# Conditional four-stage network with routed experts, an adapter and per-batch weights

A Trainium2 kernel in raw Bass, and a series of changes to it. Each change is traced through the code, then its result is given.

Each engine has its own instruction stream, and semaphores alone order the streams. Many counters start with `CREDIT` = 2, so on those `finished(n)` = n + 3 means that item n is done and `reusable(n)` = n + 1 means that item n - 2 is done. In the third stage `unit(u)` multiplies eight batches by their own `wbot` weights into PSUM bank `6 + u % 2`, and `rest2_part`, a gpsimd add and `x3_part` move the sums into the slots of `x3s`. The last stage runs T3 = 38 expert tiles: each tile of `x3s` is split into a high and a low half in one of the four slots of `xs3`, and `gate_up3`, `silu`, `mul3`, `turn3`, `down3`, `rest3` and `result3` carry it to `osb`, from where the gpsimd queue stores it.

## The inputs

The reference program's inputs, by name, type and shape:

~~~text
x: float32 [128, 32, 128]
cond_8: float32 [128, 8]
L0_cond_skill_gate: float32 [8, 128, 512]
L0_cond_skill_up: float32 [8, 128, 512]
L0_cond_skill_down: float32 [8, 512, 128]
L0_cond_shared_gate: float32 [128, 512]
L0_cond_shared_up: float32 [128, 512]
L0_cond_shared_down: float32 [512, 128]
L1_cond_W_base: float32 [128, 128]
L1_cond_b_base: float32 [128]
L1_cond_As: float32 [8, 16, 128]
L1_cond_Bs: float32 [8, 128, 16]
L2_cond_weight: float32 [8, 128, 128]
L2_cond_mask: float32 [128, 128]
L2_cond_bias: float32 [128]
L3_cond_W_up: float32 [8, 256, 128]
L3_cond_b_up: float32 [8, 256]
L3_cond_W_gate: float32 [8, 256, 128]
L3_cond_b_gate: float32 [8, 256]
L3_cond_W_down: float32 [8, 128, 256]
L3_cond_b_down: float32 [8, 128]
~~~

## The kernel

This version passes the check below. Parts that the changes do not touch are left out, as marked.

~~~python
from contextlib import ExitStack
import numpy as np
import concourse.bass as bass
from concourse import mybir
ALU = mybir.AluOpType
ACT = mybir.ActivationFunctionType
AX_X = mybir.AxisListType.X
F32 = mybir.dt.float32
F32R = mybir.dt.float32r
BF16 = mybir.dt.bfloat16
I32 = mybir.dt.int32
POOL = (mybir.EngineType.Pool,)
PE = (mybir.EngineType.PE,)
DVE = (mybir.EngineType.DVE,)
P = 128
B, S, F = 128, 32, 128
E, I0, I3, R = 8, 512, 256, 16
TOPK, LAYERS = 2, 12
TB = P // S
TB_SHIFT = TB.bit_length() - 1
T0 = (B * TOPK + E * (TB - 1)) // TB
T3 = (B + E * (TB - 1)) // TB
N0, N3 = T0 * TB, T3 * TB
G = 16
NG = B // G
# ... lines 26 to 28 left out
ZC = 4
SC = S // ZC
LOADC = 4
CREDIT = 2
C_ID, C_U, C_ONE, C_B = 0, 128, 256, 384
C_DESC = 512
C_IOTA = C_DESC + E
C_T4 = C_IOTA + N0
C_ZC = C_T4 + 72
C_Y = C_ZC + ZC
C_Q = C_Y + 3
C_S = C_Q + TB
C_END = C_S + 1
W_PART = (0, 0, 1, 1, 0, 2)
Y_PART = (0, 1, 0, 1, 2, 0)
KY = E * len(W_PART)
HB = B // 2
OB = 512 // HB
U = 8
NU = B // U
def finished(n):
    return n + 1 + CREDIT
def reusable(n):
    return n + 1
# ... lines 53 to 69 left out
def build(nc, consts_d, cond_d, xt_d, w0_d, w1_d, cond_er_d, b1_d, w2_d, mask_d, condt_d, b2_d, w3_d, b3_d, out_d):
    z_d = nc.dram_tensor("layer0_slots", (N0 * S, F), F32, kind="Internal").ap()
    w2_split = nc.dram_tensor("layer2_weight_parts", (3, E, P, F), BF16, kind="Internal").ap()
    b3_split = nc.dram_tensor("layer3_bias_split", (2, P, E * B3 // P), F32, kind="Internal").ap()
    with ExitStack() as ctx:
        def sb(name, shape, dt=F32):
            return ctx.enter_context(nc.sbuf_tensor(name, shape, dt))
        def sem(name):
            return ctx.enter_context(nc.semaphore(name))
        SIZE_A, SIZE_B, SIZE_C, SIZE_D, SIZE_W = 98304, 32768, 16384, 24576, 24576
        SIZE_ALL = SIZE_A + SIZE_B + SIZE_C + SIZE_D + SIZE_W
        sb("arena", [P, SIZE_ALL // 4])
        A = nc.sbuf_base - SIZE_ALL
        RB = A + SIZE_A
        RC = RB + SIZE_B
        RD = RC + SIZE_C
        RW = RD + SIZE_D
        def at(name, offset, shape, dt=F32):
            return nc.alloc_sbuf_tensor_at(name, shape, dt, offset=offset)
# ... lines 89 to 106 left out
        x1 = at("x1", A + 2048, [P, 3, 512])
        x1h = at("x1_hi", A + 8192, [P, 3, 512], F32R)
        x1l = at("x1_lo", A + 14336, [P, 3, 512], F32R)
        hsh = at("adapter_hi", A + 20480, [P, 2, 512], F32R)
        hsl = at("adapter_lo", A + 24576, [P, 2, 512], F32R)
        gath = at("gathered", RB, [P, ZC, TOPK, SC * F])
        w2raw = at("w2_raw", RD, [P, E, F])
        w2p = at("w2_parts", RD + 4096, [P, 3, E, F], BF16)
        mask = at("mask", RD + 12288, [P, F])
        w1raw = at("w1_raw", RD + 12800, [P, 3 * F])
        er_raw = at("cond_er_raw", RD + 14336, [P, B])
        yraw = at("cond_t_raw", RD + 14848, [P, B])
        yp = at("cond_t_parts", RD + 15360, [P, 3, B], BF16)
        ysum = at("cond_t_sum", RD + 16128, [P, B])
        b3raw = at("b3_raw", RD + 16896, [P, E * B3 // P])
        b3h = at("b3_hi", RD + 17408, [P, E * B3 // P], F32R)
        b3l = at("b3_lo", RD + 17920, [P, E * B3 // P], F32R)
        wbot = [at(f"w_bot{i}", A + 65536 * i, [P, HB, 2, F], F32R) for i in range(2)]
        x3s = at("x3_slots", RD, [P, N3 + 2 * TB, S])
        rest2 = at("layer2_rest", RD + 20480, [P, 2, U, S])
        wstk = at("w2_stack", RW, [64 + KY, F // 2, F], BF16)
        x2hl = at("x2_hi_lo", RW + 16384, [P, 2, G, 2, S], F32R)
        w3 = at("w3_hi_lo", A, [P, E, 2, W3], F32R)
        b3 = at("b3_up_gate", A + 49152, [2, E, 2 * I3], F32R)
        b3d = at("b3_down", RW + 6144, [2, E, F], F32R)
        w3raw = at("w3_raw", RW, [P, 2, W3])
        RH = A + 65536
        st = at("silu_out", RH, [P, 2, I3])
        h3 = at("hidden3", RH + 2048, [P, 2, I3])
        h3h = at("hidden3_hi", RH + 4096, [P, 2, I3], F32R)
        h3l = at("hidden3_lo", RH + 6144, [P, 2, I3], F32R)
        xs3 = at("tile_x3", RH + 8192, [P, 4, 2, P], F32R)
        osb = at("tile_out3", RH + 12288, [P, 4, F])
        yres3 = at("tile_rest3", RH + 14336, [P, 2, F])
        kc = sb("constants", [P, C_END])
        kb = sb("constants_bf16", [P, 4 * P], BF16)
        ident = kc[:, C_ID:C_ID + P]
# ... lines 144 to 173 left out
        ps = ctx.enter_context(nc.psum_tensor("ps", [P, 8, 512], F32))
        def bank(n, width=512):
            return ps[:, n, 0:width]
        def gen_out(n):
            return F // 2 * (n % 2) + OB * (n % 16 // 2)
        def gen_bank(n):
            return 2 * (n // 2 % 3) + n % 2
        def gen_slot(n, k):
            return wbot[n // 16][:, :, k, gen_out(n):gen_out(n) + OB].rearrange("p b o -> p o b")
# ... lines 183 to 230 left out
        def _(sp):
# ... lines 232 to 242 left out
            with sp.Fori(0, E // 2) as i:
                for half in range(2):
                    e = 2 * i + half
                    sp.wait_ge(stage_free, e + 1)
                    if half == 1:
                        sp.wait_ge(ws_lo, 1)
                    sp.dma_start(stage[:, 1 - half, :], w0_d[bass.ds(e, 1)].rearrange("a p n -> p (a n)")).then_inc(
                        ld_w[1 - half], 16)
            sp.wait_ge(wx_lo, E)
            sp.wait_ge(sh_down, finished(NG * 4 - 1))
            for dst, src in ((w2raw[:, :, :], w2_d), (mask[:, :], mask_d), (w1raw[:, :], w1_d), (er_raw[:, :], cond_er_d),
                             (yraw[:, :], condt_d), (b3raw[:, :], b3_d)):
                sp.dma_start(dst, src).then_inc(ld_late, 16)
            with sp.Fori(0, T0 // 2) as i:
                sp.wait_ge(m_out, finished(2 * i + 1))
                for half in range(2):
                    sp.dma_start(z_d[bass.ds(2 * P * i + P * half, P), :],
                                 ysb[:, bass.ds(i % 2, 1), half, :].rearrange("p a n -> p (a n)")).then_inc(z_done, 16)
                sp.wait_ge(z_done, 16 * 2 * (i + 1))
                sp.sem_inc(z_free, 1)
# ... lines 263 to 265 left out
            sp.wait_ge(w2_split_done, 48)
            sp.wait_ge(m_down, finished(T0 - 1))
            for half in range(2):
                for n, k in enumerate(W_PART):
# ... lines 270 to 279 left out
                    sp.wait_ge(w3_lo, e - 1)
                sp.dma_start(w3raw[:, e % 2, :], w3_d[e]).then_inc(ld_w3[e % 2], 16)
                if e == 1:
                    rows = b3_split.rearrange("k p n -> k (p n)")
                    up_gate = E * 2 * I3
                    sp.dma_start(b3d[:, :, :].rearrange("p a b -> p (a b)").bitcast(F32), rows[:, up_gate:]).then_inc(b3_rows, 16)
                    sp.wait_ge(q_mm, NU // 2)
                    sp.dma_start(b3[:, :, :].rearrange("p a b -> p (a b)").bitcast(F32), rows[:, :up_gate]).then_inc(b3_rows, 16)
            with sp.Fori(0, T3 // 4) as i:
                for k in range(4):
                    sp.wait_ge(stored[k], 16 * (i + 1))
                    sp.sem_inc(out_free, 1)
            for k in range(T3 % 4):
                sp.wait_ge(stored[k], 16 * (T3 // 4 + 1))
        @block.gpsimd
        def _(pool):
            pool.sem_inc(m_up, CREDIT)
            pool.sem_inc(stage_free, CREDIT)
            for g in range(2, NG):
                pool.wait_ge(x_hi, g + 1)
                pool.wait_ge(x_lo, g)
                pool.tensor_tensor(xt[:, g * G:(g + 1) * G, 1, :], xraw[:, g * G:(g + 1) * G, :],
                                   xt[:, g * G:(g + 1) * G, 0, :].bitcast(F32), ALU.subtract).then_inc(x_lo, 1)
            with pool.Fori(0, E // 2) as i:
                for half in range(2):
                    e = 2 * i + half
                    pool.wait_ge(wx_hi, e + 1)
                    pool.tensor_tensor(wx[:, bass.ds(e, 1), 1, :].rearrange("p a n -> p (a n)"), stage[:, 1 - half, :],
                                       wx[:, bass.ds(e, 1), 0, :].rearrange("p a n -> p (a n)").bitcast(F32),
                                       ALU.subtract).then_inc(wx_lo, 1)
                    pool.wait_ge(wx_lo, e + 1)
                    pool.sem_inc(stage_free, 1)
            pool.wait_ge(tables, 2)
            pool.wait_ge(x_lo, NG)
            def bring(dst, src, table, i, used, ready):
                _, rows = nc.values_load_multi_w_load_instructions(
                    table[0:1, bass.ds(2 * TB * i, 2 * TB)], engines=POOL, min_val=0, max_val=B - 1,
                    skip_runtime_bounds_check_because="the table holds batches")
                for half in range(2):
                    pool.wait_ge(used, reusable(2 * i + half))
                    for q in range(TB):
                        last = pool.tensor_copy(dst[:, half, :, q, :],
                                                src[:, bass.ds(rows[TB * half + q], 1), :, :].rearrange("p a k s -> p (a k) s"))
                    last.then_inc(ready, 1)
            with pool.Fori(0, T0 // 2) as i:
                bring(xs, xt, batch0, i, m_up, m_xs)
            pool.wait_ge(z_done, 16 * T0)
            z_rows = z_d.rearrange("(n s) f -> n (s f)", s=SC)
            for c in range(ZC):
                for k in range(TOPK):
                    pool.indirect_dma_start(gath[:, c, k, :], None, z_rows,
                                            bass.IndirectOffsetOnAxis(ap=idx[:, c, k:k + 1], axis=0)).then_inc(ld_g[c], 16)
            for g in range(-2, NG):
                if g + 2 < NG:
                    n = g + 2
                    pool.wait_ge(l_x1h, n + 1)
                    pool.tensor_tensor(x1l[:, n % 3, :], x1[:, n % 3, :], x1h[:, n % 3, :].bitcast(F32), ALU.subtract).then_inc(l_x1l, 1)
                if 0 <= g + 1 < NG:
                    n = g + 1
                    pool.wait_ge(l_hsh, n + 1)
                    pool.tensor_tensor(hsl[:, n % 2, :], hs[:, :], hsh[:, n % 2, :].bitcast(F32), ALU.subtract).then_inc(l_hsl, 1)
            pool.wait_ge(b3_rows, 32)
            pool.wait_ge(w2_split_done, 48)
            pool.wait_ge(y_stk, 1)
            pool.wait_ge(er_done, 1)
            pool.wait_ge(w1_lo, 1)
            pool.memset(x3s[:, :, :], 0.0).then_inc(x3_clear, 1)
            def x2_lo_part(n):
                pool.wait_ge(x2_hi, n + 1)
                pool.tensor_tensor(x2hl[:, n % 2, :, 1, :], res[:, n * G:(n + 1) * G, :],
                                   x2hl[:, n % 2, :, 0, :].bitcast(F32), ALU.subtract).then_inc(x2_lo, 1)
            x2_lo_part(0)
            x2_lo_part(1)
            for u in range(NU):
                pool.wait_ge(q_rest, u + 1)
                pool.tensor_tensor(rest2[:, u % 2, :, :], rest2[:, u % 2, :, :], res[:, u * U:(u + 1) * U, :],
                                   ALU.add).then_inc(q_sum, 1)
                if u % 2 == 1 and u // 2 + 2 < NG:
                    x2_lo_part(u // 2 + 2)
            def store(i, k, last=False):
                t = 4 * i + k
                pool.wait_ge(e_out, finished(t))
                pool.wait_ge(row_set, t + 1)
                if not last:
                    pool.wait_ge(out_free, t + 2)
                    pool.tensor_copy(row_now[:, (k + 1) % 4:(k + 1) % 4 + 1], row3[:, bass.ds(t + 1, 1)]).then_inc(row_set, 1)
                pool.indirect_dma_start(out_d.rearrange("b s f -> (b s) f"),
                                        bass.IndirectOffsetOnAxis(ap=row_now[:, k:k + 1], axis=0),
                                        osb[:, k, :], None).then_inc(stored[k], 16)
            pool.tensor_copy(row_now[:, 0:1], row3[:, 0:1]).then_inc(row_set, 1)
            with pool.Fori(0, (T3 - 2) // 4) as i:
                for k in range(4):
                    store(i, k)
            store(T3 // 4, 0)
            store(T3 // 4, 1, last=True)
        @block.scalar
        def _(act):
            for s in (sh_gelu, m_rest):
                act.sem_inc(s, CREDIT)
            act.wait_ge(max_done, 1)
            act.activation(rt[:, 0, :], cond[:, :], ACT.Exp, bias=sc[:, 1:2]).then_inc(exp_done, 1)
            act.activation(sc[:, 7:8], kc[:, 0:1], ACT.Gelu_apprx_tanh)
            for g in range(NG):
                if g == 2:
                    act.wait_ge(ld_w[0], 16)
                    act.copy(ws[:, 0, :], stage[:, 0, :]).then_inc(ws_hi, 1)
                act.wait_ge(ld_x[g * LOADC // NG], 16)
                act.copy(xt[:, g * G:(g + 1) * G, 0, :], xraw[:, g * G:(g + 1) * G, :]).then_inc(x_hi, 1)
            def sh_gelu_chunk(n, c):
                act.wait_ge(sh_gate, n + 1)
                act.wait_ge(sh_mul, reusable(n))
                act.activation(gt[:, c % 2, :], bank(2 * (c % 2)), ACT.Gelu_apprx_tanh).then_inc(sh_gelu, 1)
            def sh_hi_chunk(n, c):
                act.wait_ge(sh_mul, finished(n))
                act.wait_ge(sh_down, reusable(n))
                act.copy(hh[:, c % 2, :], h[:, c % 2, :]).then_inc(sh_hi, 1)
            def expert_hi(e, buf, count):
                act.wait_ge(ld_w[buf], 16 * count)
                act.copy(wx[:, bass.ds(e, 1), 0, :].rearrange("p a n -> p (a n)"), stage[:, buf, :]).then_inc(wx_hi, 1)
            def sh_act(g, last, e, buf, count):
                for c in range(4):
                    if not (last and c == 3):
                        sh_gelu_chunk(4 * g + c + 1, (c + 1) % 4)
                    sh_hi_chunk(4 * g + c, c)
                    if c == 1 and e is not None:
                        expert_hi(e, buf, count)
# ... lines 406 to 411 left out
            def gelu(t, par):
                act.wait_ge(m_gate, t + 1)
                act.wait_ge(m_mul, reusable(t))
                act.activation(gt[:, par, :], bank(2 * par), ACT.Gelu_apprx_tanh).then_inc(m_gelu, 1)
            def hi(t, par):
                act.wait_ge(m_turn, finished(t))
                act.wait_ge(m_down, reusable(t))
                act.copy(hh[:, par, :], bank(4 + par)).then_inc(m_hi, 1)
            def rest(t, par):
                act.wait_ge(m_down, finished(t))
                act.wait_ge(m_out, reusable(t))
                act.copy(yres[:, par, :], ps[:, 6 + par, F:2 * F]).then_inc(m_rest, 1)
            gelu(0, 0)
            gelu(1, 1)
# ... lines 426 to 437 left out
            def mix_first(c):
                act.wait_ge(ld_g[c], 16 * TOPK)
                act.activation(gath[:, c, 0, :], gath[:, c, 0, :], ACT.Copy, scale=wt[:, 0:1]).then_inc(mix1, 1)
# ... lines 441 to 457 left out
            def x2_hi_part(n):
                act.copy(x2hl[:, n % 2, :, 0, :], res[:, n * G:(n + 1) * G, :]).then_inc(x2_hi, 1)
            def gen_hi_part(n):
                act.wait_ge(gen_mm, n + 1)
                act.copy(gen_slot(n, 0), bank(gen_bank(n)).rearrange("p (o b) -> p o b", o=OB)).then_inc(gen_hi, 1)
            def rest2_part(u):
                act.wait_ge(q_mm, u + 1)
                if u >= 2:
                    act.wait_ge(q_x3, u - 1)
                act.activation(rest2[:, u % 2, :, :], bank(6 + u % 2).rearrange("p (b k s) -> p b k s", k=2, s=S)[:, :, 1, :],
                               ACT.Identity, bias=b2[:, 0:1]).then_inc(q_rest, 1)
                if u % 2 == 1 and u // 2 + 2 < NG:
                    x2_hi_part(u // 2 + 2)
            act.wait_ge(l_x2, NG)
            act.wait_ge(l_hsl, NG)
            for n in range(2):
                x2_hi_part(n)
            for n in range(16):
                gen_hi_part(n)
            act.wait_ge(x3_clear, 1)
            for u in range(NU // 2):
                gen_hi_part(16 + 2 * u)
                gen_hi_part(17 + 2 * u)
                rest2_part(u)
            for e in range(E):
                rest2_part(NU // 2 + e)
                act.wait_ge(ld_w3[e % 2], 16 * (e // 2 + 1))
                act.copy(w3[:, e, 0, :], w3raw[:, e % 2, :]).then_inc(w3_hi, 1)
            act.activation(sc[:, 7:8], kc[:, 0:1], ACT.Silu)
            def x3_hi_part(t, k):
                act.copy(xs3[:, k, 0, :].rearrange("p (q s) -> p q s", s=S), x3s[:, bass.ds(t * TB, TB), :]).then_inc(e_xhi, 1)
            def silu(t, par):
                act.wait_ge(e_in, t + 1)
                act.wait_ge(e_mul, reusable(t))
                act.activation(st[:, par, :], bank(par, I3), ACT.Silu).then_inc(e_silu, 1)
            def hi3(t, par):
                act.wait_ge(e_turn, finished(t))
                act.wait_ge(e_down, reusable(t))
                act.copy(h3h[:, par, :], bank(2 + par, I3)).then_inc(e_hi, 1)
            def rest3(t, k):
                act.wait_ge(e_down, finished(t))
                act.wait_ge(e_out, reusable(t))
                act.copy(yres3[:, k % 2, :], ps[:, 4 + k, F:2 * F]).then_inc(e_rest, 1)
            act.wait_ge(q_x3, NU)
            for t in range(4):
                x3_hi_part(t, t)
            silu(0, 0)
            silu(1, 1)
            hi3(0, 0)
            with act.Fori(0, (T3 - 2) // 4) as i:
                for k in range(4):
                    silu(4 * i + k + 2, k % 2)
                    hi3(4 * i + k + 1, (k + 1) % 2)
                    x3_hi_part(4 * i + k + 4, k)
                    rest3(4 * i + k, k)
            hi3(T3 - 1, 1)
            rest3(T3 - 2, 0)
            rest3(T3 - 1, 1)
        @block.vector
        def _(dve):
            for s in (sh_mul, m_mul, sh_lo, m_lo, e_mul, e_lo, sh_out, m_out, e_out):
                dve.sem_inc(s, CREDIT)
            steps = [0]
            def step(ins):
                steps[0] += 1
                ins.then_inc(route, 1)
                dve.wait_ge(route, steps[0])
            dve.wait_ge(ld_c, 16 * 4)
            desc = kc[:, C_DESC:C_DESC + E]
            iota = kc[:, C_IOTA:C_IOTA + N0]
            step(dve.tensor_reduce(sc[:, 0:1], cond[:, :], AX_X, ALU.max))
            dve.tensor_scalar(sc[:, 1:2], sc[:, 0:1], -1.0, None, ALU.mult).then_inc(max_done, 1)
# ... lines 530 to 548 left out
            dve.wait_ge(ws_hi, 1)
            dve.tensor_tensor(ws[:, 1, :], stage[:, 0, :], ws[:, 0, :].bitcast(F32), ALU.subtract).then_inc(ws_lo, 1)
            for g in range(2):
                dve.wait_ge(x_hi, g + 1)
                dve.tensor_tensor(xt[:, g * G:(g + 1) * G, 1, :], xraw[:, g * G:(g + 1) * G, :],
                                  xt[:, g * G:(g + 1) * G, 0, :].bitcast(F32), ALU.subtract).then_inc(x_lo, 1)
            count = rc[:, 2 * E:4 * E].rearrange("p (l e) -> p l e", l=2)
            rank = rc[:, 0:2 * E].rearrange("p (l e) -> p l e", l=2)
            full = rt[:, 8:10, :]
            end = scan[:, 1, :, E:]
            def route_counts():
                dve.wait_ge(rank_done, 1)
                step(dve.tensor_copy(rc[:, :], bank(7, 4 * E)))
                step(dve.tensor_scalar(up4[:, :, :], count, float(TB - 1), None, ALU.add))
                step(dve.tensor_scalar(up4[:, :, :], up4[:, :, :], TB_SHIFT, TB_SHIFT, ALU.logical_shift_right, ALU.logical_shift_left))
                step(dve.tensor_copy(full, up4[:, :, :]))
            def route_ends():
                a, b = scan[:, 0, :, :], scan[:, 1, :, :]
                dve.wait_ge(pair_done, 3)
                step(dve.tensor_copy(a[:, :, E:], full))
                step(dve.tensor_tensor(b[:, :, E:], a[:, :, E:], a[:, :, E - 1:2 * E - 1], ALU.add))
                step(dve.tensor_tensor(a[:, :, E:], b[:, :, E:], b[:, :, E - 2:2 * E - 2], ALU.add))
                step(dve.tensor_tensor(b[:, :, E:], a[:, :, E:], a[:, :, E - 4:2 * E - 4], ALU.add))
                step(dve.tensor_tensor(slot[:, :, :], end, full, ALU.subtract))
                step(dve.tensor_tensor(rt[:, 10:12, :], slot[:, :, :], rank, ALU.add))
            def route_slots():
                step(dve.tensor_tensor(prod[:, 0, :], rt[:, 10, :], oh[:, 0, :], ALU.mult))
                step(dve.tensor_tensor(prod[:, 1, :], rt[:, 10, :], oh[:, 1, :], ALU.mult))
                step(dve.tensor_tensor(prod[:, 2, :], rt[:, 11, :], oh[:, 0, :], ALU.mult))
                step(dve.tensor_reduce(pos[:, :], prod[:, :, :], AX_X, ALU.add))
                step(dve.tensor_copy(pos3[:, :], pos[:, 2:3]))
                step(dve.tensor_scalar(sel0[:, :], iota, pos[:, 0:1], None, ALU.is_equal))
                dve.scalar_tensor_tensor(out=sel0[:, :], in0=iota, scalar=pos[:, 1:2], in1=sel0[:, :],
                                         op0=ALU.is_equal, op1=ALU.add).then_inc(sel_done, 1)
                dve.tensor_scalar(sel3[:, :], iota[:, 0:N3], pos[:, 2:3], None, ALU.is_equal).then_inc(sel_done, 1)
                dve.tensor_scalar(before3[:, :], iota[:, 0:N3], pos[:, 2:3], None, ALU.is_gt).then_inc(sel_done, 1)
            def route_experts():
                t4 = kc[0:1, C_T4:C_T4 + 72]
                for l, (n, table) in enumerate(((72, expert0), (40, expert3))):
                    step(dve.tensor_tensor(cmp_t[0:1, :, 0:n], t4[:, None, 0:n].to_broadcast([1, E, n]),
                                           end[0:1, l, :].unsqueeze(2).to_broadcast([1, E, n]), ALU.is_ge))
                    step(dve.tensor_reduce(tmp3[0:1, 0, 0:n], cmp_t[0:1, :, 0:n].rearrange("p e t -> p t e"), AX_X, ALU.add))
                    step(dve.tensor_scalar(table[:, :], tmp3[0:1, 0, 0:n], float(E - 1), None, ALU.min))
# ... lines 592 to 607 left out
            def sh_mul_chunk(n, c):
                dve.wait_ge(sh_up, n + 1)
                dve.wait_ge(sh_gelu, finished(n))
                dve.wait_ge(sh_lo, reusable(n))
                dve.tensor_tensor(h[:, c % 2, :], gt[:, c % 2, :], bank(2 * (c % 2) + 1), ALU.mult).then_inc(sh_mul, 1)
            def sh_lo_chunk(n, c):
                dve.wait_ge(sh_hi, n + 1)
                dve.tensor_tensor(hl[:, c % 2, :], h[:, c % 2, :], hh[:, c % 2, :].bitcast(F32), ALU.subtract).then_inc(sh_lo, 1)
            def sh_result(g):
                dve.wait_ge(sh_down, finished(4 * g + 3))
                cols = res[:, g * G:(g + 1) * G, :].rearrange("p b s -> p (b s)")
                dve.tensor_tensor(cols, bank(4 + g % 2), xraw[:, g * G:(g + 1) * G, :].rearrange("p b s -> p (b s)"),
                                  ALU.add).then_inc(sh_out, 1)
# ... lines 621 to 646 left out
            def mul(t, par):
                dve.wait_ge(m_up, finished(t))
                dve.wait_ge(m_gelu, t + 1)
                dve.wait_ge(m_turn, reusable(t))
                dve.tensor_tensor(h[:, par, :], gt[:, par, :], bank(2 * par + 1), ALU.mult).then_inc(m_mul, 1)
            def lo(t, par):
                dve.wait_ge(m_hi, t + 1)
                dve.tensor_tensor(hl[:, par, :], bank(4 + par), hh[:, par, :].bitcast(F32), ALU.subtract).then_inc(m_lo, 1)
            def result(i, par):
                t = 2 * i + par
                dve.wait_ge(m_rest, finished(t))
                dve.tensor_tensor(ysb[:, bass.ds(i % 2, 1), par, :].rearrange("p a n -> p (a n)"), yres[:, par, :],
                                  bank(6 + par, F), ALU.add).then_inc(m_out, 1)
# ... lines 660 to 673 left out
            def late_step(ins):
                lates[0] += 1
                ins.then_inc(late, 1)
                dve.wait_ge(late, lates[0])
            dve.wait_ge(ld_late, 16 * 6)
            dve.tensor_scalar(er[:, :], er_raw[:, :], 2.0, None, ALU.mult).then_inc(er_done, 1)
            dve.wait_ge(w1_hi, 1)
            dve.tensor_tensor(w1[:, 1, :], w1raw[:, :], w1[:, 0, :].bitcast(F32), ALU.subtract).then_inc(w1_lo, 1)
            late_step(dve.tensor_tensor(w2raw[:, :, :], w2raw[:, :, :], mask[:, None, :].to_broadcast([P, E, F]), ALU.mult))
            for k in range(3):
# ... lines 684 to 698 left out
            dve.wait_ge(b3_hi, 1)
            dve.tensor_tensor(b3l[:, :], b3raw[:, :], b3h[:, :].bitcast(F32), ALU.subtract).then_inc(b3_lo, 1)
            def mix(c):
                dve.wait_ge(mix1, c + 1)
                dve.scalar_tensor_tensor(out=gath[:, c, 0, :], in0=gath[:, c, 1, :], scalar=wt[:, 1:2],
                                         in1=gath[:, c, 0, :], op0=ALU.mult, op1=ALU.add).then_inc(mix2, 1)
            def cols(g):
                return res[:, :, 4 * g:4 * g + 4].rearrange("p b s -> p s b")
            def grp(ap):
                return ap.rearrange("p (s b) -> p s b", s=4)
# ... lines 709 to 728 left out
            def gen_lo_part(n):
                dve.wait_ge(gen_hi, n + 1)
                dve.tensor_tensor(gen_slot(n, 1), bank(gen_bank(n)).rearrange("p (o b) -> p o b", o=OB),
                                  gen_slot(n, 0).bitcast(F32), ALU.subtract).then_inc(gen_lo, 1)
            def x3_part(u, slots):
                dve.wait_ge(q_sum, u + 1)
                for j in range(U):
                    last = dve.tensor_tensor(x3s[:, bass.ds(slots[j], 1), :].rearrange("p a s -> p (a s)"),
                                             ps[:, 6 + u % 2, 2 * j * S:(2 * j + 1) * S], rest2[:, u % 2, j, :], ALU.add)
                last.then_inc(q_x3, 1)
            def slots_of(n):
                _, slots = nc.values_load_multi_w_load_instructions(
                    slot3[0:1, n * G:(n + 1) * G], engines=DVE, min_val=0, max_val=N3 - 1,
                    skip_runtime_bounds_check_because="the table holds slots")
                return slots
# ... lines 744 to 750 left out
                    if u % 2 == 1:
                        slots = slots_of(u // 2)
                    x3_part(u - 1, slots[(u - 1) % 2 * U:])
            for e in range(E):
                u = NU // 2 - 1 + e
                if u % 2 == 0:
                    slots = slots_of(u // 2)
                x3_part(u, slots[u % 2 * U:])
                dve.wait_ge(w3_hi, e + 1)
                dve.tensor_tensor(w3[:, e, 1, :], w3raw[:, e % 2, :], w3[:, e, 0, :].bitcast(F32), ALU.subtract).then_inc(w3_lo, 1)
            x3_part(NU - 1, slots[U:])
            def mul3(t, par):
                dve.wait_ge(e_silu, t + 1)
                dve.wait_ge(e_turn, reusable(t))
                dve.tensor_tensor(h3[:, par, :], st[:, par, :], ps[:, par, I3:2 * I3], ALU.mult).then_inc(e_mul, 1)
            def lo3(t, par):
                dve.wait_ge(e_hi, t + 1)
                dve.tensor_tensor(h3l[:, par, :], bank(2 + par, I3), h3h[:, par, :].bitcast(F32), ALU.subtract).then_inc(e_lo, 1)
            def x3_lo_part(t, k):
                dve.wait_ge(e_xhi, t + 1)
                dve.tensor_tensor(xs3[:, k, 1, :].rearrange("p (q s) -> p q s", s=S), x3s[:, bass.ds(t * TB, TB), :],
                                  xs3[:, k, 0, :].rearrange("p (q s) -> p q s", s=S).bitcast(F32), ALU.subtract).then_inc(e_xlo, 1)
            def result3(t, k):
                dve.wait_ge(e_rest, t + 1)
                dve.tensor_tensor(osb[:, k, :], yres3[:, k % 2, :], bank(4 + k, F), ALU.add).then_inc(e_out, 1)
            for t in range(4):
                x3_lo_part(t, t)
            mul3(0, 0)
            mul3(1, 1)
            lo3(0, 0)
            with dve.Fori(0, (T3 - 2) // 4) as i:
                for k in range(4):
                    mul3(4 * i + k + 2, k % 2)
                    lo3(4 * i + k + 1, (k + 1) % 2)
                    x3_lo_part(4 * i + k + 4, k)
                    dve.wait_ge(out_free, 4 * i + k + 1)
                    result3(4 * i + k, k)
            lo3(T3 - 1, 1)
            for t in (T3 - 2, T3 - 1):
                dve.wait_ge(out_free, t + 1)
                result3(t, t % 4)
        @block.tensor
        def _(pe):
            for s in (sh_down, m_turn, m_down, e_turn, e_down):
                pe.sem_inc(s, CREDIT)
            def split_product(out, w, m, start=True, stop=True):
                for n, (a, b) in enumerate(((0, 0), (0, 1), (1, 0))):
                    last = pe.matmul(out, w[a], m[b], start=start and n == 0, stop=stop and n == 2)
                return last
            pe.wait_ge(pair_done, 2)
            pe.wait_ge(route, 1)
            pe.matmul(ps[:, 7, 0:2 * E], before, pair[:, :], start=True, stop=True)
            pe.matmul(ps[:, 7, 2 * E:4 * E], ones, pair[:, :], start=True, stop=True).then_inc(rank_done, 1)
            def sh_in(g, n, c):
                if c == 0:
                    pe.wait_ge(x_lo, g + 1)
                pe.wait_ge(sh_mul, reusable(n))
                m = [xt[:, bass.ds(g * G, G), k, :] for k in range(2)]
                for what, sem_ in ((0, sh_gate), (1, sh_up)):
                    w = [ws[:, k, what * I0 + c * P:what * I0 + (c + 1) * P] for k in range(2)]
                    out = bank(2 * (c % 2) + what).rearrange("p (b s) -> p b s", s=S)
                    split_product(out, w, m).then_inc(sem_, 1)
            def sh_down_(g, par, n, c):
                if c == 0:
                    pe.wait_ge(sh_out, reusable(g))
                pe.wait_ge(sh_lo, finished(n))
                w = [ws[:, k, 2 * I0 + c * P:2 * I0 + (c + 1) * P] for k in range(2)]
                split_product(bank(4 + par), w, (hh[:, c % 2, :], hl[:, c % 2, :]), start=c == 0, stop=c == 3).then_inc(sh_down, 1)
            def sh_pe(g, par, last):
                for c in range(4):
                    if c < 2:
                        sh_in(g, 4 * g + c + 2, c + 2)
                    elif not last:
                        sh_in(g + 1, 4 * g + c + 2, c - 2)
                    sh_down_(g, par, 4 * g + c, c)
# ... lines 826 to 835 left out
            pe.matmul(ps[:, 6, N3:2 * N3], ones, sel3[:, :], start=True, stop=True)
            pe.matmul(ps[:, 6, 2 * N3:3 * N3], ones, before3[:, :], start=True, stop=True).then_inc(slots_done, 1)
            sh_pe(NG - 2, 0, False)
            sh_pe(NG - 1, 1, True)
            def experts(table, start, count):
                _, e = nc.values_load_multi_w_load_instructions(
                    table[0:1, bass.ds(start, count)], engines=PE, min_val=0, max_val=E - 1,
                    skip_runtime_bounds_check_because="the table holds experts")
                return e
            def both_products(out, x, w, e, inner, start, last_stop):
                halves = out.rearrange("p (k n) -> p k n", k=2)
                for c in range(inner // P):
                    down = w[:, bass.ds(e, 1), :, 2 * inner + c * P:2 * inner + (c + 1) * P].rearrange("p a k n -> p (a k) n")
                    for n, v in enumerate(x):
                        last = pe.matmul(halves, v[:, c * P:(c + 1) * P], down, start=start and c == 0 and n == 0,
                                         stop=last_stop and c == inner // P - 1 and n == 1, skip_group_check=True)
                return last
            def weights(w, e, k, a, b):
                return w[:, bass.ds(e, 1), k, a:b].rearrange("p a n -> p (a n)")
            def gate_up(t, par, e):
                pe.wait_ge(m_xs, t + 1)
                pe.wait_ge(m_mul, reusable(t))
                x = [xs[:, par, k, :, :].rearrange("p q s -> p (q s)") for k in range(2)]
                for what, sem_ in ((0, m_gate), (1, m_up)):
                    w = [weights(wx, e, k, what * I0, (what + 1) * I0) for k in range(2)]
                    split_product(bank(2 * par + what), x, w).then_inc(sem_, 1)
            def turn(t, par):
                pe.wait_ge(m_mul, finished(t))
                pe.wait_ge(m_lo, reusable(t))
                for c in range(4):
                    last = pe.transpose(bank(4 + par)[:, c * P:(c + 1) * P], h[:, par, c * P:(c + 1) * P], ident)
                last.then_inc(m_turn, 1)
            def down(t, par, e):
                pe.wait_ge(m_lo, finished(t))
                pe.wait_ge(m_out, reusable(t))
                both_products(bank(6 + par, 2 * F), (hh[:, par, :], hl[:, par, :]), wx, e, I0, True, True).then_inc(m_down, 1)
            pe.wait_ge(sh_out, finished(NG - 1))
            pe.wait_ge(tables, 2)
            pe.wait_ge(wx_lo, E)
# ... lines 875 to 887 left out
            down(T0 - 1, 1, e1)
            pe.wait_ge(m_out, finished(T0 - 1))
            pe.wait_ge(w1_lo, 1)
            A_, WB, BB = ([w1[:, k, n * F:(n + 1) * F] for k in range(2)] for n in range(3))
            for g in range(-2, NG):
                if g + 2 < NG:
# ... lines 894 to 897 left out
                    for s in range(4):
                        col = (4 * (n % 2) + s) * F
                        last = pe.transpose(bank(n % 2)[:, s * P:(s + 1) * P], gath[:, n // 2, 0, col:col + F], ident)
                    last.then_inc(l_turn, 1)
                if 0 <= g + 1 < NG:
                    n = g + 1
# ... lines 904 to 907 left out
                if g >= 0:
# ... lines 909 to 911 left out
                    pe.wait_ge(l_hsl, g + 1)
                    split_product(bank(4 + g % 2), BB, (hsh[:, g % 2, :], hsl[:, g % 2, :]), start=False).then_inc(l_o, 1)
            def gen_pair(n):
                if n >= 6:
                    pe.wait_ge(gen_lo, n - 4)
                b0 = n // 16 * HB
                for k in range(OB):
                    for half in range(2):
                        row = 64 * half
                        last = pe.matmul(ps[:, gen_bank(n + half), k * HB:(k + 1) * HB],
                                         wstk[row:row + KY, OB * (n % 16 // 2) + k, :],
                                         ystk[row:row + KY, b0:b0 + HB], start=True, stop=True)
                last.then_inc(gen_mm, 2)
            def unit(u):
                pe.wait_ge(x2_lo, u // 2 + 1)
                if u >= 2:
                    pe.wait_ge(q_x3, u - 1)
                for j in range(U):
                    b = u * U + j
                    x = x2hl[:, b // G % 2, b % G, :, :].rearrange("p k s -> p (k s)")
                    for k in range(2):
                        last = pe.matmul(ps[:, 6 + u % 2, 2 * j * S:2 * (j + 1) * S], wbot[b // HB][:, b % HB, k, :], x,
                                         start=k == 0, stop=k == 1)
                last.then_inc(q_mm, 1)
            pe.wait_ge(w2_stack, 16 * 2 * len(W_PART))
            pe.wait_ge(y_stk, 1)
            pe.wait_ge(l_x2, NG)
            for n in range(0, 16, 2):
                gen_pair(n)
            for u in range(NU // 2):
                gen_pair(16 + 2 * u)
                if u == 0:
                    pe.wait_ge(gen_lo, 16)
                unit(u)
            pe.wait_ge(gen_lo, 32)
            for u in range(NU // 2, NU):
                unit(u)
            def gate_up3(t, k, e):
                pe.wait_ge(e_xlo, t + 1)
                pe.wait_ge(e_mul, reusable(t))
                x = [xs3[:, k, n, :] for n in range(2)]
                for n in range(2):
                    pe.matmul(bank(4 + k, 2 * F), x[n], ident_r[:, n * P:(n + 2) * P], start=n == 0, stop=False,
                              skip_group_check=True)
                w = [weights(w3, e, n, 0, 2 * I3) for n in range(2)]
                split_product(bank(k % 2), x, w, stop=False)
                pe.matmul(bank(k % 2), ones_r[:, :], b3[:, bass.ds(e, 1), :].rearrange("p a n -> p (a n)"),
                          start=False, stop=True).then_inc(e_in, 1)
            def turn3(t, par):
                pe.wait_ge(e_mul, finished(t))
                pe.wait_ge(e_lo, reusable(t))
                for c in range(2):
                    last = pe.transpose(bank(2 + par)[:, c * P:(c + 1) * P], h3[:, par, c * P:(c + 1) * P], ident)
                last.then_inc(e_turn, 1)
            def down3(t, k, e):
                pe.wait_ge(e_lo, finished(t))
                both_products(bank(4 + k, 2 * F), (h3h[:, k % 2, :], h3l[:, k % 2, :]), w3, e, I3, False, False)
                pe.matmul(bank(4 + k, F), ones_r[:, :], b3d[:, bass.ds(e, 1), :].rearrange("p a n -> p (a n)"),
                          start=False, stop=True, skip_group_check=True).then_inc(e_down, 1)
            pe.wait_ge(w3_lo, E)
            pe.wait_ge(b3_rows, 64)
# ... lines 973 to 988 left out
def kernel(**inputs):
# ... lines 990 to 995 left out
    def mlp(gate, up, down, inner):
        return _np.concatenate([gate, up, down.reshape(inner // P, P, F).transpose(1, 0, 2).reshape(P, inner)], axis=1)
# ... lines 998 to 1003 left out
    rows[:, 0:KY] = _np.tile(cond.T, (KY // E, 1))
# ... lines 1005 to 1022 left out
    args = [nc.dram_tensor(k, a.shape, _mybir.dt.from_np(a.dtype), kind="ExternalInput").ap() for k, a in arrays.items()]
    args.append(nc.dram_tensor("out", (N3, S, F), _mybir.dt.float32, kind="ExternalOutput").ap())
# ... lines 1025 to 1028 left out
~~~

## The check

Each version is built for the chip and then run in the instruction-level simulator with its race detector on. The run must end, and the outputs must be finite and agree with the reference within bounds. A version can fail by a data race (a PSUM bank conflict among them), a semaphore race, a deadlock, NaN or inf, wrong values, a read of memory that it has not written, or a refusal by the build. The simulator fills memory that was never written with NaN and refuses most reads of bytes that still belong to an earlier tile.

## Change 1, to the kernel above

~~~diff
--- before.py
+++ after.py
@@ -356,6 +356,10 @@
                                    ALU.add).then_inc(q_sum, 1)
                 if u % 2 == 1 and u // 2 + 2 < NG:
                     x2_lo_part(u // 2 + 2)
+            def x3_lo_part(t, k):
+                pool.wait_ge(e_xhi, t + 1)
+                pool.tensor_tensor(xs3[:, k, 1, :].rearrange("p (q s) -> p q s", s=S), x3s[:, bass.ds(t * TB, TB), :],
+                                   xs3[:, k, 0, :].rearrange("p (q s) -> p q s", s=S).bitcast(F32), ALU.subtract).then_inc(e_xlo, 1)
             def store(i, k, last=False):
                 t = 4 * i + k
                 pool.wait_ge(e_out, finished(t))
@@ -367,8 +371,11 @@
                                         bass.IndirectOffsetOnAxis(ap=row_now[:, k:k + 1], axis=0),
                                         osb[:, k, :], None).then_inc(stored[k], 16)
             pool.tensor_copy(row_now[:, 0:1], row3[:, 0:1]).then_inc(row_set, 1)
+            for t in range(3):
+                x3_lo_part(t, t)
             with pool.Fori(0, (T3 - 2) // 4) as i:
                 for k in range(4):
+                    x3_lo_part(4 * i + k + 3, (k + 3) % 4)
                     store(i, k)
             store(T3 // 4, 0)
             store(T3 // 4, 1, last=True)
@@ -499,7 +506,7 @@
                 act.wait_ge(e_out, reusable(t))
                 act.copy(yres3[:, k % 2, :], ps[:, 4 + k, F:2 * F]).then_inc(e_rest, 1)
             act.wait_ge(q_x3, NU)
-            for t in range(4):
+            for t in range(3):
                 x3_hi_part(t, t)
             silu(0, 0)
             silu(1, 1)
@@ -507,8 +514,8 @@
             with act.Fori(0, (T3 - 2) // 4) as i:
                 for k in range(4):
                     silu(4 * i + k + 2, k % 2)
+                    x3_hi_part(4 * i + k + 3, (k + 3) % 4)
                     hi3(4 * i + k + 1, (k + 1) % 2)
-                    x3_hi_part(4 * i + k + 4, k)
                     rest3(4 * i + k, k)
             hi3(T3 - 1, 1)
             rest3(T3 - 2, 0)
@@ -766,15 +773,9 @@
             def lo3(t, par):
                 dve.wait_ge(e_hi, t + 1)
                 dve.tensor_tensor(h3l[:, par, :], bank(2 + par, I3), h3h[:, par, :].bitcast(F32), ALU.subtract).then_inc(e_lo, 1)
-            def x3_lo_part(t, k):
-                dve.wait_ge(e_xhi, t + 1)
-                dve.tensor_tensor(xs3[:, k, 1, :].rearrange("p (q s) -> p q s", s=S), x3s[:, bass.ds(t * TB, TB), :],
-                                  xs3[:, k, 0, :].rearrange("p (q s) -> p q s", s=S).bitcast(F32), ALU.subtract).then_inc(e_xlo, 1)
             def result3(t, k):
                 dve.wait_ge(e_rest, t + 1)
                 dve.tensor_tensor(osb[:, k, :], yres3[:, k % 2, :], bank(4 + k, F), ALU.add).then_inc(e_out, 1)
-            for t in range(4):
-                x3_lo_part(t, t)
             mul3(0, 0)
             mul3(1, 1)
             lo3(0, 0)
@@ -782,7 +783,6 @@
                 for k in range(4):
                     mul3(4 * i + k + 2, k % 2)
                     lo3(4 * i + k + 1, (k + 1) % 2)
-                    x3_lo_part(4 * i + k + 4, k)
                     dve.wait_ge(out_free, 4 * i + k + 1)
                     result3(4 * i + k, k)
             lo3(T3 - 1, 1)
~~~

The change moves `x3_lo_part` from the vector to the gpsimd queue and prepares `xs3` three tiles ahead instead of four. Two things are to be checked: whether `gate_up3` has finished with an `xs3` slot before `x3_hi_part` and `x3_lo_part` refill it, and whether the waits in `store` never hold back an `e_xlo` increment that those same waits depend on.

Tile t uses slot t % 4 of `xs3`. In the scalar loop, `x3_hi_part(4 * i + k + 3, (k + 3) % 4)` refills the slot of tile 4i + k - 1. In front of it `silu(4 * i + k + 2, k % 2)` waits for `e_in` at 4i + k + 3. `gate_up3` adds one on its last matmul, and the Trainium skill's TensorE page says that matmuls complete in program order, so the old tile's reads are over. That `gate_up3` had itself waited for `e_xlo`, so the gpsimd read of the old high half is over too. The low half is rewritten after `pool.wait_ge(e_xhi, t + 1)`, behind the same copy.

`store` for tile t waits for `e_out` at t + 3, hence for `result3(t)` and `rest3(t)`. For the tiles of the loop the latter is queued behind `silu(t + 2)`, which needs `gate_up3(t + 2)` and `e_xlo` at t + 3. The gpsimd queue places `x3_lo_part` for tiles 0 to t + 3 ahead of that store, t + 4 increments. The last waits on a copy queued before `rest3(t)`. The `out_free` wait stands ahead of the store's own DMA, as it does in the passing kernel, so it needs earlier stores at most, and no circle forms.

Verdict: it passes the check.

Result: the version passed the check.

## Change 2, on top of change 1

~~~diff
--- before.py
+++ after.py
@@ -122,7 +122,7 @@
         b3h = at("b3_hi", RD + 17408, [P, E * B3 // P], F32R)
         b3l = at("b3_lo", RD + 17920, [P, E * B3 // P], F32R)
         wbot = [at(f"w_bot{i}", A + 65536 * i, [P, HB, 2, F], F32R) for i in range(2)]
-        x3s = at("x3_slots", RD, [P, N3 + 2 * TB, S])
+        x3s = at("x3_slots", RD, [P, N3 + TB, S])
         rest2 = at("layer2_rest", RD + 20480, [P, 2, U, S])
         wstk = at("w2_stack", RW, [64 + KY, F // 2, F], BF16)
         x2hl = at("x2_hi_lo", RW + 16384, [P, 2, G, 2, S], F32R)
@@ -773,6 +773,10 @@
             def lo3(t, par):
                 dve.wait_ge(e_hi, t + 1)
                 dve.tensor_tensor(h3l[:, par, :], bank(2 + par, I3), h3h[:, par, :].bitcast(F32), ALU.subtract).then_inc(e_lo, 1)
+            def x3_lo_part(t, k):
+                dve.wait_ge(e_xhi, t + 1)
+                dve.tensor_tensor(xs3[:, k, 1, :].rearrange("p (q s) -> p q s", s=S), x3s[:, bass.ds(t * TB, TB), :],
+                                  xs3[:, k, 0, :].rearrange("p (q s) -> p q s", s=S).bitcast(F32), ALU.subtract).then_inc(e_xlo, 1)
             def result3(t, k):
                 dve.wait_ge(e_rest, t + 1)
                 dve.tensor_tensor(osb[:, k, :], yres3[:, k % 2, :], bank(4 + k, F), ALU.add).then_inc(e_out, 1)
~~~

The change shortens `x3s` from `N3 + 2 * TB` to `N3 + TB` slots and defines an `x3_lo_part` in the vector block. Two things are to be checked: whether the vector block's `x3_lo_part` leaves the writes to `xs3` and the count of `e_xlo` correct, and whether the furthest tile that `x3_hi_part` and the gpsimd `x3_lo_part` read lies inside `x3s`.

In the version it starts from, the vector stream of the last stage is made of calls to `mul3`, `lo3` and `result3`, with the `out_free` waits. The added `def x3_lo_part(t, k):` is a local Python function of the vector block, and none of the calls there names it; the gpsimd block has its own function of that name. A function that is not called emits no instruction. So gpsimd alone writes `xs3[:, k, 1, :]`, and `e_xlo` receives 3 increments before the loop and 36 inside it, one per tile from 0 to 38. `gate_up3` for the last tile, 37, waits for 38.

The loops make (38 - 2) // 4 = 9 trips, so `4 * i + k + 3` peaks at 32 + 3 + 3 = 38. `bass.ds(t * TB, TB)` then covers slots 152 to 155, and `x3s` now has 152 + 4 = 156. Tile 38 is past the 38 tiles in use, and `pool.memset(x3s[:, :, :], 0.0)` has given its slots a value. The buffer takes 156 * 32 * 4 = 19968 bytes, below `rest2` at `RD + 20480`.

Verdict: it passes the check.

Result: the version passed the check.

## Change 3, on top of change 1

~~~diff
--- before.py
+++ after.py
@@ -122,7 +122,7 @@
         b3h = at("b3_hi", RD + 17408, [P, E * B3 // P], F32R)
         b3l = at("b3_lo", RD + 17920, [P, E * B3 // P], F32R)
         wbot = [at(f"w_bot{i}", A + 65536 * i, [P, HB, 2, F], F32R) for i in range(2)]
-        x3s = at("x3_slots", RD, [P, N3 + 2 * TB, S])
+        x3s = at("x3_slots", RD, [P, N3 + TB, S])
         rest2 = at("layer2_rest", RD + 20480, [P, 2, U, S])
         wstk = at("w2_stack", RW, [64 + KY, F // 2, F], BF16)
         x2hl = at("x2_hi_lo", RW + 16384, [P, 2, G, 2, S], F32R)
@@ -506,7 +506,7 @@
                 act.wait_ge(e_out, reusable(t))
                 act.copy(yres3[:, k % 2, :], ps[:, 4 + k, F:2 * F]).then_inc(e_rest, 1)
             act.wait_ge(q_x3, NU)
-            for t in range(3):
+            for t in range(4):
                 x3_hi_part(t, t)
             silu(0, 0)
             silu(1, 1)
~~~

The change shortens `x3s` to `N3 + TB` slots and has the scalar queue run `x3_hi_part` for four tiles, not three, before its loop. Two things are to be checked: whether every tile read from `x3s` lies inside it, and whether `e_xhi` at `t + 1` means that the high half of tile `t` in `xs3` is final when `x3_lo_part` reads it.

The loops make 9 trips and read tile `4 * i + k + 3`, at most 38, which covers slots 152 to 155. `x3s` has 156 slots, so every read lies inside it.

`x3_hi_part(t, t)` now runs for tiles 0 to 3 before the loop, which brings `e_xhi` to 4. The first loop trip still calls `x3_hi_part(4 * i + k + 3, (k + 3) % 4)`, which is tile 3 in slot 3 a second time. On gpsimd, `x3_lo_part(3, 3)` waits for `e_xhi` at 4, so the first copy releases it and `e_xlo` reaches 4. `gate_up3` for tile 3 waits for that and for `e_mul` at 4, which is 2 of credit plus `mul3(0)` and `mul3(1)`; neither needs the scalar loop. It may thus be reading `xs3[:, 3, 0, :]` while the second copy writes it, since the last waits ahead of that copy are those of `silu(2, 0)`, whose `e_in` at 3 covers `gate_up3` through tile 2.

Later tiles suffer a second fault: the repeated copy lifts `e_xhi` to 5, so `x3_lo_part(4, 0)` may subtract tile 0's high half. The overlap on slot 3 comes first.

Verdict: it fails with a data race.

Result: the version failed with a data race.

~~~text
RaceCondition: Single-core race (core 0)
WRITE(tile_x3_98) without proper synchronization with prior op READ(tile_x3_98) which is PE instruction #2202, but this WRITE is only synchronized with PE instructions through #2191.
Prior Instruction I-4557 :  PE Matmult out=[dt.float32@ps_set+512:[[4096, 128], [1, 512]]] in=[dt.float32r@w3_hi_lo_90_set:R[PE_tmp_4555][[12288, 128], [1, 512]], dt.float32r@tile_x3_98_set+768:[[1024, 128], [1, 128]]] start_tensor_calc=False stop_tensor_calc=False tile_size=(128, 128) tile_position=(0, 0) 
Current Instruction I-1116 : ACT TensorCopy out=[dt.float32r@tile_x3_98_set+768:[[1024, 128], [1, 128]]] in=[dt.float32@x3_slots_86_set:R[Activation_tmp_1123][[4992, 128], [1, 128]]]  update:S[l3_x_hi]++1
~~~
